# A change to a kernel

A Trainium2 kernel in Tile for eight cores. Each change is traced through the code before it is run; then its result is given, and at the end why.

## The inputs

From the reference program:

~~~python
kernel_name = 'mk_xattn_ffn_d1_seqx_r8_694b48'
~~~

The reference program's inputs, by name, type and shape, before any split over the cores:

~~~text
x: bfloat16 [8, 256, 128]
ctx_2048: bfloat16 [8, 512, 256]
L0_xattn_w_qkv: bfloat16 [384, 128]
L0_xattn_w_proj: bfloat16 [128, 128]
L0_xattn_b_proj: bfloat16 [128]
L0_ffn_conf_w: bfloat16 [8, 128]
L0_ffn_conf_b: bfloat16 [8]
L0_ffn_gate_w: bfloat16 [8, 512, 128]
L0_ffn_up_w: bfloat16 [8, 512, 128]
L0_ffn_down_w: bfloat16 [8, 128, 512]
L0_ffn_wealth: bfloat16 [8]
~~~

## The kernel

This version passes the check below. Lines that stand in the diff are not repeated here, as marked.

~~~python
from concourse import bass, mybir
from concourse.masks import make_identity
F32 = mybir.dt.float32
BF = mybir.dt.bfloat16
ACT = mybir.ActivationFunctionType
ALU = mybir.AluOpType
AX = mybir.AxisListType
ENG = mybir.EngineType
SAFE = 60.0
GROUPS = [list(range(8))]
def input_shard_spec():
    d = ("core_a", "core_b", "hbm")
    return {
        "x": (d, None, None),
        "ctx_2048": (d, None, None),
        "L0_ffn_gate_w": (d, None, None),
        "L0_ffn_up_w": (d, None, None),
        "L0_ffn_down_w": (d, None, None),
    }
def kernel(tc, ins, outs):
    nc = tc.nc
    out = outs[0]
    x, ctx = ins["x"], ins["ctx_2048"]
    NI = 2
    with (
# ... lines 26 to 34 stand in the diff
        nc.sync.dma_start(out=x_sb[:, 0, :], in_=x[0, 0:128, :])
        nc.sync.dma_start(out=wq_sb[:], in_=ins["L0_xattn_w_qkv"][:, :].rearrange("(t p) c -> p t c", p=128))
        nc.sync.dma_start(out=ctx_sb[:], in_=ctx[0].rearrange("(t p) c -> p t c", p=128))
        nc.sync.dma_start(out=x_sb[:, 1, :], in_=x[0, 128:256, :])
        gw_sb = cp.tile([128, 4, 128], BF, name="gw_sb")
        uw_sb = cp.tile([128, 4, 128], BF, name="uw_sb")
        dw_sb = cp.tile([128, 512], BF, name="dw_sb")
        nc.sync.dma_start(out=gw_sb[:], in_=ins["L0_ffn_gate_w"][0].rearrange("(t p) c -> p t c", p=128))
        nc.sync.dma_start(out=uw_sb[:], in_=ins["L0_ffn_up_w"][0].rearrange("(t p) c -> p t c", p=128))
        nc.sync.dma_start(out=dw_sb[:], in_=ins["L0_ffn_down_w"][0])
        wp_sb = cp.tile([128, 128], BF, name="wp_sb")
        nc.sync.dma_start(out=wp_sb[:], in_=ins["L0_xattn_w_proj"][:, :])
        cw_sb = cp.tile([8, 128], BF, name="cw_sb")
        nc.sync.dma_start(out=cw_sb[:], in_=ins["L0_ffn_conf_w"][:, :])
        bp_sb = cp.tile([128, 128], BF, name="bp_sb")
        nc.sync.dma_start(out=bp_sb[:], in_=ins["L0_xattn_b_proj"][:].partition_broadcast(128))
        cb_sb = cp.tile([1, 8], BF, name="cb_sb")
        nc.sync.dma_start(out=cb_sb[:], in_=ins["L0_ffn_conf_b"][:].unsqueeze(0))
        we_sb = cp.tile([128, 8], BF, name="we_sb")
        nc.sync.dma_start(out=we_sb[:], in_=ins["L0_ffn_wealth"][:].partition_broadcast(128))
        with tc.manual_schedule(engines={ENG.PE, ENG.Activation, ENG.DVE, ENG.Pool}):
            ident = cp.tile([128, 128], BF, name="ident")
            msk = cp.tile([128, 16], BF, name="msk")
            warm = cp.tile([128, 512], BF, name="warm")
            epst = cp.tile([128, 1], F32, name="epst")
            ones1 = cp.tile([1, 128], BF, name="ones1")
            hwe = cp.tile([128, 8], F32, name="hwe")
            neghalf = cp.tile([128, 1], F32, name="neghalf")
            vx = cp.tile([128, 6, 16, 9], BF, name="vx")
            iota8 = cp.tile([128, 8], F32, name="iota8")
            okt = cp.tile([16, 2], BF, name="okt")
            aT_fb = cp.tile([128, 256], BF, name="aT_fb")
            nc.vector.memset(warm[:], 0.0)
            nc.vector.memset(epst[:], 1e-5)
            wqm = cp.tile([128, 544], BF, name="wqm")
            nc.vector.memset(wqm[:], 0.0)
            qfull = cp.tile([128, 2, 16, 128], BF, name="qfull")
            nc.vector.memset(qfull[:, 0], 0.0)
            make_identity(nc, ident[:])
            nc.gpsimd.memset(msk[:], 1.0)
            nc.gpsimd.affine_select(out=msk[:], in_=msk[:], pattern=[[-8, 16]], base=0, channel_multiplier=1, compare_op=ALU.is_ge, fill=0.0)
            nc.gpsimd.affine_select(out=msk[:], in_=msk[:], pattern=[[8, 16]], base=7, channel_multiplier=-1, compare_op=ALU.is_ge, fill=0.0)
            nc.gpsimd.memset(neghalf[:], -0.5)
            nc.gpsimd.memset(ones1[:], 1.0)
            ones8 = cp.tile([128, 8], F32, name="ones8")
            nc.gpsimd.memset(ones8[:], 1.0)
            nc.gpsimd.memset(vx[:, :, :, 8:9], 1.0)
            nc.gpsimd.iota(iota8[:], pattern=[[1, 8]], base=0, channel_multiplier=0, allow_small_or_imprecise_dtypes=True)
            def ln_first(src):
                st = wp.tile([128, 6], F32, name="st")
                nc.vector.bn_stats(out=st[:], in_=src)
                return st
            def ln_second(st, act=False):
                mv = wp.tile([128, 2], F32, name="mv")
                rs = wp.tile([128, 1], F32, name="rs")
                nc.vector.bn_aggr(out=mv[:], in_=st[:])
                if act:
                    nc.scalar.activation(out=rs[:], in_=mv[:, 1:2], func=ACT.Sqrt, bias=epst[:])
                    nc.vector.reciprocal(out=rs[:], in_=rs[:])
                else:
                    nc.gpsimd.tensor_tensor(out=mv[:, 1:2], in0=mv[:, 1:2], in1=epst[:], op=ALU.add)
                    nc.gpsimd.tensor_tensor(out=rs[:], in0=mv[:, 1:2], in1=neghalf[:], op=ALU.pow)
                return mv, rs
            def ln_apply(src, dst, mv, rs):
                nc.vector.tensor_scalar(out=dst, in0=src, scalar1=mv[:, 0:1], scalar2=rs[:], op0=ALU.subtract, op1=ALU.mult)
            xn = cp.tile([128, 2, 128], BF, name="xn")
            wqT = cp.tile([128, 3, 128], BF, name="wqT")
            kT = cp.tile([128, 768], BF, name="kT")
            xnT = cp.tile([128, 256], BF, name="xnT")
# ... lines 104 to 114 stand in the diff
                for j in range(4):
                    nc.tensor.matmul(ps(j), wqm[:, j * 128:(j + 1) * 128], xnT[:, t * 128:(t + 1) * 128], start=True, stop=True)
                fills()
            def q_spread(t):
                for hq in range(4):
                    r = slice(hq * 32, hq * 32 + 32)
                    nc.vector.tensor_copy(out=qfull[r, t, hq * 4:hq * 4 + 4, :], in_=qblk[r, t])
# ... lines 122 to 129 stand in the diff
            nc.vector.tensor_copy(
                out=wqm[:].rearrange("p (j x) -> p j x", x=136)[:, :, 0:128].rearrange("p j (a b) -> p j a b", b=32)[:, :, :, 0:8],
                in_=ps[:, 0, :].rearrange("p (a j d) -> p j a d", j=4, d=8))
            st1 = ln_first(x_sb[:, 1, :])
            xn_transpose(0)
            for t in range(4):
                nc.tensor.transpose(psk[:, t, :], ctx_sb[:, t, 0:128], ident[:])
# ... lines 137 to 143 stand in the diff
            q_block(0, lambda j: psq[j // 2][:, (j % 2) * 128:(j % 2) * 128 + 128], q_fill0)
            ln_apply(x_sb[:, 1, :], xn[:, 1, :], mv1, rs1)
            q_spread(0)
            nc.gpsimd.memset(okt[:, 1:2], 1.0)
            nc.gpsimd.memset(qfull[:, 1], 0.0)
            nc.gpsimd.memset(aT_fb[:], 0.0)
            nc.gpsimd.tensor_copy(out=vx[:, 0:4, :, 0:8], in_=ctx_sb[:, :, 128:256].rearrange("p t (h d) -> p t h d", d=8))
            SC = 8 ** -0.5
            x1 = cp.tile([128, 2, 128], F32, name="x1")
            x2 = cp.tile([128, 2, 128], BF, name="x2")
            x2T = cp.tile([128, 256], BF, name="x2T")
            JOIN = (5, 6, 7)
            x2w = cp.tile([128, len(JOIN), 128], BF, name="x2w")
            x2wT = cp.tile([128, len(JOIN), 128], BF, name="x2wT")
            comb = cp.tile([128, 2, 8], F32, name="comb")
            xb = cp.tile([128, 2, 128], F32, name="xb")
            ob = cp.tile([128, 2, 128], BF, name="ob")
            wT = [cp.tile([128, 4, 128], BF, name=f"wT{j}") for j in range(3)]
            wall = [cp.tile([128, 8, 4, 128], BF, name=f"wall{j}") for j in range(3)]
            wpT = cp.tile([128, 128], BF, name="wpT")
            cwT = cp.tile([128, 8], BF, name="cwT")
# ... lines 165 to 171 stand in the diff
                        r = slice(hq * 32, hq * 32 + 32)
                        nc.tensor.matmul(sp[:, b, :], kT[r, kt * 128:(kt + 1) * 128], qblk[r, t, :, :].rearrange("p a b -> p (a b)"), start=True, stop=True)
                    else:
                        nc.tensor.matmul(sp[:, b, :], kT[:, kt * 128:(kt + 1) * 128],
                                         qfull[:, t, hq * 4:hq * 4 + 4, :].rearrange("p a b -> p (a b)"), start=True, stop=True)
            def s_exp(g):
                sp = sps.pop(g)
                pes[g] = pe = pp.tile([128, 2, 4, 128], BF, name="pe", tag="pe")
                nc.scalar.activation(out=pe[:].rearrange("p a b c -> p a (b c)"), in_=sp[:], func=ACT.Exp, scale=SC)
            def pv_unit(o, pe, j):
                for b in range(2):
                    u = 2 * j + b
                    kt, hq = u // 4, u % 4
                    for hh in range(4):
                        h = hq * 4 + hh
                        nc.tensor.matmul(o[:, h, :], pe[:, b, hh, :], vx[:, kt, h, :],
                                         start=(u == 0 and hh == 0), stop=(kt == 5), skip_group_check=True)
# ... lines 189 to 210 stand in the diff
                if j < 2:
                    nc.vector.tensor_copy(out=wT[j][:], in_=ps[:])
                else:
                    nc.vector.tensor_scalar(out=wT[j][:], in0=ps[:], scalar1=0.5, scalar2=None, op0=ALU.mult)
            def wgather():
                with tc.collective(replica_groups=GROUPS, shared_outs=[w[:] for w in wall], sems=3) as cc:
                    for j in range(3):
                        cc.remote_dma_broadcast_einops(
                            wall[j][:].rearrange("p r a b -> p r (a b)"), wT[j][:].rearrange("p a b -> p (a b)"), remote_sem=cc.sems[j], repeat="R p f -> S p R f")
# ... lines 220 to 226 stand in the diff
                nc.vector.tensor_copy(out=cwT[:], in_=ps[:, 1, 0:8])
                nc.gpsimd.tensor_scalar(out=hwe[:], in0=we_sb[:], scalar1=0.5, scalar2=None, op0=ALU.mult)
                for t in range(2):
                    nc.gpsimd.tensor_tensor(out=xb[:, t, :], in0=x_sb[:, t, :], in1=bp_sb[:], op=ALU.add)
            def chain(t, o):
                S = {}
                def d0():
                    rd = wp.tile([128, 16], F32, name="rd")
                    nc.vector.reciprocal(out=rd[:], in_=o[:, :, 8])
# ... lines 236 to 247 stand in the diff
                def p2b1():
                    S["st"] = ln_first(x1[:, t, :])
                def p2b2():
                    S["mv"], S["rs"] = ln_second(S["st"])
                def p2b():
                    p2b1()
                    p2b2()
# ... lines 255 to 265 stand in the diff
                    S["z"] = z = wp.tile([128, 8], F32, name="z")
                    nc.scalar.activation(out=z[:], in_=S["lg"][:], func=ACT.Tanh, scale=0.5)
                def p6a():
                    z = S["z"]
                    nc.vector.scalar_tensor_tensor(out=z[:], in0=z[:], scalar=1.0, in1=hwe[:], op0=ALU.add, op1=ALU.mult)
                    S["m8"] = m8 = wp.tile([128, 8], F32, name="m8")
                    nc.vector.max(out=m8[:], in_=z[:])
                def p6m():
                    z, m8 = S["z"], S["m8"]
                    S["mid"] = mid = wp.tile([128, 1], F32, name="mid")
                    nc.vector.tensor_scalar(out=mid[:], in0=m8[:, 0:1], scalar1=m8[:, 1:2], scalar2=-0.5, op0=ALU.add, op1=ALU.mult)
                def p6i():
                    z, m8 = S["z"], S["m8"]
                    S["i8"] = i8 = wp.tile([128, 8], mybir.dt.uint32, name="i8")
                    nc.vector.max_index(i8[:], m8[:], z[:])
                def p6b():
                    hot = wp.tile([128, 2, 8], F32, name="hot")
                    nc.vector.tensor_tensor(
                        out=hot[:], in0=iota8[:].unsqueeze(1).to_broadcast([128, 2, 8]),
                        in1=S["i8"][:, 0:2].unsqueeze(2).to_broadcast([128, 2, 8]), op=ALU.is_equal)
                    S["top"] = top = wp.tile([128, 8], F32, name="top")
                    nc.vector.tensor_tensor(out=top[:], in0=hot[:, 0, :], in1=hot[:, 1, :], op=ALU.add)
                def p6h():
                    S["hot"] = hot = wp.tile([128, 2, 8], F32, name="hot")
                    nc.vector.tensor_tensor(
                        out=hot[:], in0=iota8[:].unsqueeze(1).to_broadcast([128, 2, 8]),
                        in1=S["i8"][:, 0:2].unsqueeze(2).to_broadcast([128, 2, 8]), op=ALU.is_equal)
                def p7p():
                    hot, th = S["hot"], S["th"]
                    top = wp.tile([128, 8], F32, name="top")
                    nc.gpsimd.tensor_tensor(out=th[:], in0=th[:], in1=ones8[:], op=ALU.add)
                    nc.gpsimd.tensor_tensor(out=top[:], in0=hot[:, 0, :], in1=hot[:, 1, :], op=ALU.add)
                    nc.gpsimd.tensor_tensor(out=comb[:, t, :], in0=th[:], in1=top[:], op=ALU.mult)
                def x2_weigh():
# ... lines 300 to 352 stand in the diff
                hh = F[u]["hh"]
                for c in range(4):
                    h = hh[c // 2][:, c % 2, :] if isinstance(hh, list) else hh[:, c, :]
                    nc.tensor.matmul(dn[:], h, wall[2][:, e, c, :], start=(c == 0 and not (join and e != JOIN[0])), stop=(c == 3 and not (join and e != JOIN[-1])))
            def f_acc(u):
                t, e = u
                dn = F.pop(u)["dn"]
                if t == 0 or e not in JOIN:
                    sc = wp.tile([128, 128], F32, name="sc")
                    nc.scalar.activation(out=sc[:], in_=dn[:], func=ACT.Copy, scale=comb[:, t, e:e + 1])
# ... lines 363 to 384 stand in the diff
                with tc.collective(replica_groups=GROUPS, shared_outs=[every[:, t]], sems=1) as cc:
                    cc.remote_dma_broadcast_einops(every[:, t], ob[:, t, :], remote_sem=cc.sems[0], repeat="R p f -> S p R f")
                    cc.wait_inc(cc.sems[0], 16, acquire=[every[:, t]])
                nc.sync.dma_start(out=out[:, t * 128:(t + 1) * 128, :].rearrange("b p c -> p b c"), in_=every[:, t])
            sq = cp.tile([128, 1024], BF, name="sq")
            nmax = cp.tile([16, 4], F32, name="nmax")
            flag = cp.tile([1, 1], mybir.dt.int32, name="flag")
            af = cp.tile([128, 2, 16, 8], BF, name="af")
            def sq_ctx():
                nc.vector.tensor_tensor(out=sq[:, 0:512], in0=kT[:, 0:512], in1=kT[:, 0:512], op=ALU.mult)
            def sq_self():
# ... lines 396 to 413 stand in the diff
            def true_max_attention():
                for t in range(2):
                    with tc.For_i(0, 16) as h:
# ... lines 417 to 423 stand in the diff
                        nm = wp.tile([128, 1], F32, name="nm")
                        nc.vector.tensor_reduce(out=nm[:], in_=sf[:, 0:768], axis=AX.X, op=ALU.max)
# ... lines 426 to 432 stand in the diff
                        nc.vector.tensor_copy(out=pT[:], in_=pt[:])
                        of = sf[:, 768:777]
                        for kt in range(6):
                            nc.tensor.matmul(of, pT[:, kt, :], vx[:, kt, bass.ds(h, 1), :].rearrange("p a b -> p (a b)"), start=(kt == 0), stop=(kt == 5))
# ... lines 437 to 443 stand in the diff
                nc.vector.memset(qfull[:], 0.0)
                nc.vector.memset(vx[:, :, :, 0:8], 0.0)
                for pe in pes.values():
                    nc.vector.memset(pe[:], 1.0)
                for o in O.values():
                    nc.vector.memset(o[:], 0.0)
                for sp in sps.values():
                    nc.vector.memset(sp[:], 0.0)
            def do_if():
                fv = nc.values_load(flag[0:1, 0:1], min_val=0, max_val=1, skip_runtime_bounds_check_because="only whether it is zero is used")
                with tc.If(fv, preferred_fallthrough_block=False):
                    true_max_attention()
            O = {}
# ... lines 457 to 463 stand in the diff
                def f():
                    if t not in C:
                        C[t] = chain(t, O[t])
                    C[t][n]()
                return f
            def fn(f, *a):
                return lambda: f(*a)
            us = [(0, e) for e in range(8)]
            items = {
                0: [],
                1: [self_kq],
                2: [fn(wtrans, 1), self_v],
                3: [fn(wtrans, 2), wgather, sq_ctx],
                4: [sq_self, norm_ctx],
                5: [norm_self, fn(pv, 0), fn(pv, 1)],
                6: [fn(pv, 2), fn(pv, 3), norm_count, norm_flag],
                7: [fn(pv, 4)],
                8: [do_if, self_q1, fn(q_spread, 1), fn(pv, 5)],
                9: [fn(pv, 6), fn(pv, 7)],
                10: [fn(pv, 8), fn(pv, 9)],
                11: [small_trans, fn(pv, 10)],
                12: [fn(pv, 11), ch(0, "d0")],
                13: [ch(0, "p1"), fn(pv, 12)],
                14: [ch(0, "p2a"), ch(0, "p2b"), fn(pv, 13)],
                15: [ch(0, "p2c"), fn(pv, 14)],
                16: [fn(pv, 15)],
                17: [ch(0, "p3"), fn(pv, 16)],
                18: [fn(f_gu_, us[0]), ch(0, "p4"), fn(pv, 17)],
                19: [fn(f_silu, us[0], True), ch(0, "p5"), fn(f_mul, us[0], True), ch(0, "p6a"), ch(0, "p6m"), ch(0, "p6i"), ch(0, "p6b"), fn(pv, 18)],
                20: [fn(pv, 19), fn(f_gu_, us[1])],
                21: [fn(pv, 20)],
                22: [fn(f_silu, us[1], True), ch(0, "p7a"), ch(0, "p7b"), fn(f_mul, us[1], True), fn(f_down, us[0]), fn(pv, 21)],
                23: [fn(pv, 22), fn(f_gu_, us[2]), fn(pv, 23)],
            }
            s_mm(0)
            s_mm(1)
            wtrans(0)
            self_x()
            for g in range(24):
                s_exp(g)
                if g + 2 < 24:
                    s_mm(g + 2)
                for f in items[g]:
                    f()
            units = [(0, e) for e in range(NI, 8)] + [(1, e) for e in range(8)]
            n = len(units)
# ... lines 510 to 525 stand in the diff
            def hook(h):
                for c in h.get(k, ()):
                    ch(1, c)()
            for k in range(n + 1):
                hook(act)
                if k + 1 < n - 1:
                    f_silu(units[k + 1])
                elif k + 1 == n - 1:
                    f_last_silu(units[k + 1])
                if k == 0:
                    f_acc(us[1])
                if k >= LAG:
# ... lines 538 to 543 stand in the diff
                    f_last_mul(units[k])
                hook(dve)
                if k >= 1:
                    f_down(units[k - 1])
                hook(pe)
                if 1 <= k < LAG - 1:
# ... lines 550 to 559 stand in the diff
~~~

## The check

Each version is built for the chip and then run in the instruction-level simulator with its race detector on. The run must end, and the outputs must be finite and agree with the reference within bounds. A version can fail by a data race, a semaphore race, a deadlock, NaN or inf, wrong values, a read of memory that it has not written, or a refusal by the build. The simulator fills memory that was never written with NaN and refuses most reads of bytes that still belong to an earlier tile. Tile gives a tile its slot at its first write; tiles of one tag take their slots in the order in which the code first writes them, while other ready work may be reordered; a deadlock over slots is found when the kernel is built.

## Change 1, to the kernel above

~~~diff
--- before.py
+++ after.py
@@ -26,9 +26,19 @@
         tc.sbuf_pool(name="const", bufs=1) as cp,
         tc.sbuf_pool(name="work", bufs=3) as wp,
         tc.sbuf_pool(name="pexp", bufs=9) as pp,
-        tc.psum_pool(name="psS", bufs=3) as psS,
-        tc.psum_pool(name="psA", bufs=2) as psA,
+        tc.psum_pool(name="ps", bufs=1) as psp,
     ):
+        BANK = 2048
+        late = []
+        def s_tile(shape, dt, name):
+            return psp.tile(shape, dt, name=name, tag="s", bufs=3, offset=0)
+        def bank_tile(b, shape, dt, name):
+            return psp.tile(shape, dt, name=name, tag=f"b{b}", bufs=1, offset=b * BANK)
+        def a_tile(shape, dt, name):
+            if not late:
+                return psp.tile(shape, dt, name=name, tag="a", bufs=2, offset=6 * BANK)
+            late[0] += 1
+            return bank_tile(5 + late[0] % 3, shape, dt, name)
         x_sb = cp.tile([128, 2, 128], BF, name="x_sb")
         wq_sb = cp.tile([128, 3, 128], BF, name="wq_sb")
         ctx_sb = cp.tile([128, 4, 256], BF, name="ctx_sb")
@@ -104,11 +114,11 @@
             qT = cp.tile([128, 256], BF, name="qT")
             qblk = cp.tile([128, 2, 4, 128], BF, name="qblk")
             def warm_up(n):
-                ps = psS.tile([128, 2, 512], F32, name="wps", tag="s")
+                ps = s_tile([128, 2, 512], F32, "wps")
                 for i in range(n):
                     nc.tensor.matmul(ps[:, 0, :], warm[:, 0:128], warm[:], start=True, stop=True)
             def xn_transpose(t):
-                ps = psA.tile([128, 128], BF, name="pst", tag="a")
+                ps = a_tile([128, 128], BF, "pst")
                 nc.tensor.transpose(ps[:], xn[:, t, :], ident[:])
                 nc.vector.tensor_copy(out=xnT[:, t * 128:(t + 1) * 128], in_=ps[:])
             def q_block(t, ps, fills):
@@ -122,8 +132,8 @@
             warm_up(6)
             mv0, rs0 = ln_second(ln_first(x_sb[:, 0, :]), True)
             nc.scalar.preload_act_table_set("exp_and_others")
-            ps = psS.tile([128, 3, 128], BF, name="pst", tag="s")
-            psk = psS.tile([128, 4, 128], BF, name="pst", tag="s")
+            ps = s_tile([128, 3, 128], BF, "pst")
+            psk = s_tile([128, 4, 128], BF, "pst")
             for t in range(3):
                 nc.tensor.transpose(ps[:, t, :], wq_sb[:, t, :], ident[:])
             ln_apply(x_sb[:, 0, :], xn[:, 0, :], mv0, rs0)
@@ -137,7 +147,7 @@
             nc.scalar.copy(out=kT[:, 0:512], in_=psk[:].rearrange("p a b -> p (a b)"))
             mv1, rs1 = ln_second(st1)
             nc.vector.tensor_copy(out=wqT[:], in_=ps[:])
-            psq = [psA.tile([128, 512], F32, name="psq", tag="a") for _ in range(2)]
+            psq = [a_tile([128, 512], F32, "psq") for _ in range(2)]
             def q_fill0():
                 for b, e in ((0, nc.vector.tensor_copy), (1, nc.scalar.copy)):
                     e(out=qblk[:, 0, 2 * b:2 * b + 2, :], in_=psq[b][:, 0:256].rearrange("p (j c) -> p j c", c=128))
@@ -165,7 +175,7 @@
             sps, pes = {}, {}
             def s_mm(g):
                 t, j = divmod(g, 12)
-                sps[g] = sp = psS.tile([128, 2, 512], F32, name="sp", tag="s")
+                sps[g] = sp = s_tile([128, 2, 512], F32, "sp")
                 for b in range(2):
                     kt, hq = divmod(2 * j + b, 4)
                     if g < 2:
@@ -189,22 +199,22 @@
             def self_x():
                 xn_transpose(1)
             def self_kq():
-                qk = psA.tile([128, 2, 256], F32, name="qk", tag="a")
+                qk = a_tile([128, 2, 256], F32, "qk")
                 nc.tensor.matmul(qk[:, 0, :], wqT[:, 1, :], xnT[:], start=True, stop=True)
                 nc.tensor.matmul(qk[:, 1, :], wqT[:, 0, :], xnT[:], start=True, stop=True)
                 nc.vector.tensor_copy(out=kT[:, 512:768], in_=qk[:, 0, :])
                 nc.vector.tensor_copy(out=qT[:], in_=qk[:, 1, :])
             def self_q1():
-                psq = psA.tile([128, 4, 128], F32, name="psq", tag="a")
+                psq = a_tile([128, 4, 128], F32, "psq")
                 q_block(1, lambda j: psq[:, j, :], lambda: nc.vector.tensor_copy(out=qblk[:, 1], in_=psq[:]))
             def self_v():
-                vs = psA.tile([128, 2, 128], F32, name="vs", tag="a")
+                vs = a_tile([128, 2, 128], F32, "vs")
                 for t in range(2):
                     nc.tensor.matmul(vs[:, t, :], xnT[:, t * 128:(t + 1) * 128], wqT[:, 2, :], start=True, stop=True)
                 nc.vector.tensor_copy(out=vx[:, 4:6, :, 0:8], in_=vs[:].rearrange("p t (h d) -> p t h d", d=8))
             def wtrans(j):
                 srcw = (gw_sb, uw_sb, dw_sb)[j]
-                ps = psA.tile([128, 4, 128], BF, name="pst", tag="a")
+                ps = a_tile([128, 4, 128], BF, "pst")
                 for t in range(4):
                     s = srcw[:, t, :] if j < 2 else srcw[:, t * 128:(t + 1) * 128]
                     nc.tensor.transpose(ps[:, t, :], s, ident[:])
@@ -220,7 +230,7 @@
                     for j in range(3):
                         cc.wait_inc(cc.sems[j], 16, acquire=[wall[j][:]])
             def small_trans():
-                ps = psA.tile([128, 2, 128], BF, name="pst", tag="a")
+                ps = a_tile([128, 2, 128], BF, "pst")
                 nc.tensor.transpose(ps[:, 0, :], wp_sb[:], ident[:])
                 nc.tensor.transpose(ps[:, 1, 0:8], cw_sb[:], ident[0:8, 0:8])
                 nc.vector.tensor_copy(out=wpT[:], in_=ps[:, 0, :])
@@ -236,12 +246,12 @@
                     S["a"] = a = wp.tile([128, 16, 8], BF, name="a")
                     nc.vector.tensor_tensor(out=a[:], in0=o[:, :, 0:8], in1=rd[:].unsqueeze(2).to_broadcast([128, 16, 8]), op=ALU.mult)
                 def p1():
-                    ps = psA.tile([128, 128], BF, name="pst", tag="a")
+                    ps = a_tile([128, 128], BF, "pst")
                     nc.tensor.transpose(ps[:], S["a"][:].rearrange("p h d -> p (h d)"), ident[:])
                     S["aT"] = aT = wp.tile([128, 128], BF, name="aT")
                     nc.vector.tensor_copy(out=aT[:], in_=ps[:])
                 def p2a():
-                    pj = psA.tile([128, 128], F32, name="pj", tag="a")
+                    pj = a_tile([128, 128], F32, "pj")
                     nc.tensor.matmul(pj[:], aT_fb[:, t * 128:(t + 1) * 128], wpT[:], start=True, stop=False)
                     nc.tensor.matmul(pj[:], S["aT"][:], wpT[:], start=False, stop=True)
                     nc.vector.tensor_tensor(out=x1[:, t, :], in0=pj[:], in1=xb[:, t, :], op=ALU.add)
@@ -255,11 +265,11 @@
                 def p2c():
                     ln_apply(x1[:, t, :], x2[:, t, :], S["mv"], S["rs"])
                 def p3():
-                    ps = psA.tile([128, 128], BF, name="pst", tag="a")
+                    ps = a_tile([128, 128], BF, "pst")
                     nc.tensor.transpose(ps[:], x2[:, t, :], ident[:])
                     nc.vector.tensor_copy(out=x2T[:, t * 128:(t + 1) * 128], in_=ps[:])
                 def p4():
-                    S["lg"] = lg = psA.tile([128, 8], F32, name="lg", tag="a")
+                    S["lg"] = lg = a_tile([128, 8], F32, "lg")
                     nc.tensor.matmul(lg[:], ones1[:], cb_sb[:], start=True, stop=False)
                     nc.tensor.matmul(lg[:], x2T[:, t * 128:(t + 1) * 128], cwT[:], start=False, stop=True)
                 def p5():
@@ -300,53 +310,66 @@
                     for i, e in enumerate(JOIN):
                         nc.vector.tensor_scalar(out=x2w[:, i, :], in0=x2[:, t, :], scalar1=comb[:, t, e:e + 1], scalar2=None, op0=ALU.mult)
                 def x2_turn():
-                    ps = psA.tile([128, 4, 128], BF, name="pst", tag="a")
+                    ps = a_tile([128, 4, 128], BF, "pst")
                     for i in range(len(JOIN)):
                         nc.tensor.transpose(ps[:, i, :], x2w[:, i, :], ident[:])
-                    nc.vector.tensor_copy(out=x2wT[:], in_=ps[:, 0:len(JOIN), :])
+                    S["xw"] = ps
+                def x2_back():
+                    nc.vector.tensor_copy(out=x2wT[:], in_=S["xw"][:, 0:len(JOIN), :])
                 def p7a():
                     S["th"] = th = wp.tile([128, 8], F32, name="th8")
                     nc.scalar.activation(out=th[:], in_=S["z"][:], func=ACT.Tanh, bias=S["mid"][:])
                 def p7b():
                     nc.vector.scalar_tensor_tensor(out=comb[:, t, :], in0=S["th"][:], scalar=1.0, in1=S["top"][:], op0=ALU.add, op1=ALU.mult)
-                return dict(d0=d0, p1=p1, p2a=p2a, p2b=p2b, p2b1=p2b1, p2b2=p2b2, p2c=p2c, p3=p3, p4=p4, p5=p5, p6a=p6a, p6m=p6m, p6i=p6i, p6h=p6h, p7p=p7p, x2_weigh=x2_weigh, x2_turn=x2_turn, p6b=p6b, p7a=p7a, p7b=p7b)
+                return dict(d0=d0, p1=p1, p2a=p2a, p2b=p2b, p2b1=p2b1, p2b2=p2b2, p2c=p2c, p3=p3, p4=p4, p5=p5, p6a=p6a, p6m=p6m, p6i=p6i, p6h=p6h, p7p=p7p, x2_weigh=x2_weigh, x2_turn=x2_turn, x2_back=x2_back, p6b=p6b, p7a=p7a, p7b=p7b)
             def tokens(t, e, half):
                 if half == 1 and t == 1 and e in JOIN:
                     return x2wT[:, JOIN.index(e), :]
                 return x2T[:, t * 128:(t + 1) * 128]
             def f_gu(t, e):
-                gu = psS.tile([128, 2, 4, 128], F32, name="gu", tag="s")
+                gu = s_tile([128, 2, 4, 128], F32, "gu")
                 for half in range(2):
                     for c in range(4):
                         nc.tensor.matmul(gu[:, half, c, :], wall[half][:, e, c, :], tokens(t, e, half), start=True, stop=True)
                 return gu
             F = {}
             def f_gu_(u):
-                F[u] = {"gu": f_gu(*u)}
+                t, e = u
+                gu = f_gu(t, e)
+                F[u] = {"ga": gu[:, 0], "up": gu[:, 1]}
+            GATE, UP = (2, 0), (3, 1, 4)
+            def f_gu1(i):
+                t, e = u = units[i]
+                ga = bank_tile(GATE[(i - 1) % 2], [128, 4, 128], F32, "ga")
+                up = bank_tile(UP[(i - 1) % 3], [128, 4, 128], F32, "up")
+                for half, ps in enumerate((ga, up)):
+                    for c in range(4):
+                        nc.tensor.matmul(ps[:, c, :], wall[half][:, e, c, :], tokens(t, e, half), start=True, stop=True)
+                F[u] = {"ga": ga[:], "up": up[:]}
             def f_silu(u, tanh=False):
                 F[u]["sil"] = sil = wp.tile([128, 4, 128], BF, name="sil")
                 if tanh:
-                    nc.scalar.activation(out=sil[:], in_=F[u]["gu"][:, 0], func=ACT.Tanh, scale=0.5)
+                    nc.scalar.activation(out=sil[:], in_=F[u]["ga"], func=ACT.Tanh, scale=0.5)
                 else:
-                    nc.scalar.activation(out=sil[:], in_=F[u]["gu"][:, 0], func=ACT.Silu)
+                    nc.scalar.activation(out=sil[:], in_=F[u]["ga"], func=ACT.Silu)
             def f_mul(u, tanh=False, part=(0, 1)):
-                gu, sil = F[u]["gu"], F[u]["sil"]
+                ga, up, sil = F[u]["ga"], F[u]["up"], F[u]["sil"]
                 if tanh and 0 in part:
                     F[u]["th"] = th = wp.tile([128, 4, 128], BF, name="th")
-                    nc.vector.scalar_tensor_tensor(out=th[:], in0=sil[:], scalar=1.0, in1=gu[:, 0], op0=ALU.add, op1=ALU.mult)
+                    nc.vector.scalar_tensor_tensor(out=th[:], in0=sil[:], scalar=1.0, in1=ga, op0=ALU.add, op1=ALU.mult)
                 if tanh and 1 in part:
                     F[u]["hh"] = hh = wp.tile([128, 4, 128], BF, name="hh")
-                    nc.vector.scalar_tensor_tensor(out=hh[:], in0=gu[:, 1], scalar=0.5, in1=F[u]["th"][:], op0=ALU.mult, op1=ALU.mult)
+                    nc.vector.scalar_tensor_tensor(out=hh[:], in0=up, scalar=0.5, in1=F[u]["th"][:], op0=ALU.mult, op1=ALU.mult)
                 if not tanh:
                     F[u]["hh"] = hh = wp.tile([128, 4, 128], BF, name="hh")
-                    nc.vector.tensor_tensor(out=hh[:], in0=gu[:, 1], in1=sil[:], op=ALU.mult)
+                    nc.vector.tensor_tensor(out=hh[:], in0=up, in1=sil[:], op=ALU.mult)
             def f_down(u):
                 t, e = u
                 join = t == 1 and e in JOIN
                 if join and e != JOIN[0]:
                     dn = F["join"]
                 else:
-                    dn = psA.tile([128, 128], F32, name="dn", tag="a")
+                    dn = a_tile([128, 128], F32, "dn")
                 if join:
                     F["join"] = dn
                 F[u]["dn"] = dn
@@ -363,22 +386,17 @@
                     nc.gpsimd.tensor_tensor(out=(x1 if e < 7 else ob)[:, t, :], in0=sc[:], in1=x1[:, t, :], op=ALU.add)
                 elif e == JOIN[-1]:
                     nc.vector.tensor_tensor(out=ob[:, t, :], in0=dn[:], in1=x1[:, t, :], op=ALU.add)
-            def f_last_gu(u):
-                t, e = u
-                ga = psS.tile([128, 4, 128], F32, name="ga", tag="s")
-                up = psS.tile([128, 4, 128], F32, name="up", tag="s")
-                sil = wp.tile([128, 4, 128], BF, name="sil")
-                for half, ps in enumerate((ga, up)):
-                    for c in range(4):
-                        nc.tensor.matmul(ps[:, c, :], wall[half][:, e, c, :], tokens(t, e, half), start=True, stop=True)
-                F[u] = {"ga": ga, "up": up, "sil": sil}
             def f_last_silu(u):
-                nc.scalar.activation(out=F[u]["sil"][:], in_=F[u]["ga"][:], func=ACT.Silu)
+                F[u]["sil"] = []
+                for c in (0, 2):
+                    sil = wp.tile([128, 2, 128], BF, name=f"sil{c}")
+                    nc.scalar.activation(out=sil[:], in_=F[u]["ga"][:, c:c + 2], func=ACT.Silu)
+                    F[u]["sil"].append(sil)
             def f_last_mul(u):
                 F[u]["hh"] = []
                 for c in (0, 2):
                     hh = wp.tile([128, 2, 128], BF, name=f"hh{c}")
-                    nc.vector.tensor_tensor(out=hh[:], in0=F[u]["up"][:, c:c + 2], in1=F[u]["sil"][:, c:c + 2], op=ALU.mult)
+                    nc.vector.tensor_tensor(out=hh[:], in0=F[u]["up"][:, c:c + 2], in1=F[u]["sil"][c // 2][:], op=ALU.mult)
                     F[u]["hh"].append(hh)
             every = cp.tile([128, 2, 8, 128], BF, name="every")
             def send(t):
@@ -396,18 +414,18 @@
                 nc.vector.tensor_tensor(out=sq[:, 512:768], in0=kT[:, 512:768], in1=kT[:, 512:768], op=ALU.mult)
                 nc.vector.tensor_tensor(out=sq[:, 768:1024], in0=qT[:], in1=qT[:], op=ALU.mult)
             def norm_ctx():
-                pn = psA.tile([16, 512], F32, name="pn", tag="a")
+                pn = a_tile([16, 512], F32, "pn")
                 nc.tensor.matmul(pn[:], msk[:], sq[:, 0:512], start=True, stop=True)
                 nc.vector.tensor_reduce(out=nmax[:, 0:1], in_=pn[:], axis=AX.X, op=ALU.max)
             def norm_self():
-                pn = psA.tile([16, 2, 256], F32, name="pn", tag="a")
+                pn = a_tile([16, 2, 256], F32, "pn")
                 nc.tensor.matmul(pn[:].rearrange("p a b -> p (a b)"), msk[:], sq[:, 512:1024], start=True, stop=True)
                 nc.vector.tensor_reduce(out=nmax[:, 1:3], in_=pn[:], axis=AX.X, op=ALU.max)
                 nc.vector.scalar_tensor_tensor(out=nmax[:, 3:4], in0=nmax[:, 0:1], scalar=nmax[:, 1:2], in1=nmax[:, 2:3], op0=ALU.max, op1=ALU.mult)
                 nc.vector.tensor_scalar(out=okt[:, 0:1], in0=nmax[:, 3:4], scalar1=8.0 * SAFE * SAFE, scalar2=None, op0=ALU.is_le)
             pfs = {}
             def norm_count():
-                pfs[0] = pf = psA.tile([1, 1], F32, name="pf", tag="a")
+                pfs[0] = pf = a_tile([1, 1], F32, "pf")
                 nc.tensor.matmul(pf[:], okt[:, 0:1], okt[:, 1:2], start=True, stop=True)
             def norm_flag():
                 nc.vector.tensor_scalar(out=flag[:], in0=pfs[0][:], scalar1=15.5, scalar2=None, op0=ALU.is_lt)
@@ -417,7 +435,7 @@
                         ql_t = wp.tile([128, 128], BF, name="ql")
                         nc.vector.tensor_tensor(out=ql_t[:], in0=qT[:, t * 128:(t + 1) * 128], in1=msk[:, bass.ds(h, 1)].to_broadcast([128, 128]), op=ALU.mult)
                         ql = ql_t[:]
-                        sp = psS.tile([128, 2, 512], F32, name="sp", tag="s")
+                        sp = s_tile([128, 2, 512], F32, "sp")
                         sf = sp[:].rearrange("p a b -> p (a b)")
                         nc.tensor.matmul(sf[:, 0:512], ql, kT[:, 0:512], start=True, stop=True)
                         nc.tensor.matmul(sf[:, 512:768], ql, kT[:, 512:768], start=True, stop=True)
@@ -426,7 +444,7 @@
                         nc.vector.tensor_scalar(out=nm[:], in0=nm[:], scalar1=-SC, scalar2=None, op0=ALU.mult)
                         pq = wp.tile([128, 768], BF, name="pq")
                         nc.scalar.activation(out=pq[:], in_=sf[:, 0:768], func=ACT.Exp, scale=SC, bias=nm[:])
-                        pt = psA.tile([128, 6, 128], BF, name="pt", tag="a")
+                        pt = a_tile([128, 6, 128], BF, "pt")
                         for kt in range(6):
                             nc.tensor.transpose(pt[:, kt, :], pq[:, kt * 128:(kt + 1) * 128], ident[:])
                         pT = wp.tile([128, 6, 128], BF, name="pT")
@@ -437,7 +455,7 @@
                         rf = wp.tile([128, 1], F32, name="rf")
                         nc.vector.reciprocal(out=rf[:], in_=of[:, 8:9])
                         nc.vector.tensor_scalar(out=af[:, t, bass.ds(h, 1), :].rearrange("p a b -> p (a b)"), in0=of[:, 0:8], scalar1=rf[:], scalar2=None, op0=ALU.mult)
-                    pt = psA.tile([128, 128], BF, name="pt", tag="a")
+                    pt = a_tile([128, 128], BF, "pt")
                     nc.tensor.transpose(pt[:], af[:, t].rearrange("p h d -> p (h d)"), ident[:])
                     nc.vector.tensor_copy(out=aT_fb[:, t * 128:(t + 1) * 128], in_=pt[:])
                 nc.vector.memset(kT[:], 0.0)
@@ -457,7 +475,7 @@
             def pv(g):
                 t, j = divmod(g, 12)
                 if j == 0:
-                    O[t] = psA.tile([128, 16, 9], F32, name="o", tag="a")
+                    O[t] = a_tile([128, 16, 9], F32, "o")
                 pv_unit(O[t], pes.pop(g), j)
             C = {}
             def ch(t, n):
@@ -510,16 +528,18 @@
             f_silu(units[0], True)
             f_acc(us[0])
             ch(1, "d0")()
-            f_gu_(units[1])
+            f_gu1(1)
             f_mul(units[0], True, (0,))
             f_down(us[1])
             ch(1, "p1")()
-            f_gu_(units[2])
+            f_gu1(2)
             f_mul(units[0], True, (1,))
             ch(1, "p2a")()
+            late.append(-1)
             act = {6: ["p7a", "p7p"]}
             act_late = {4: ["p5", "p6a", "p6m"]}
-            dve = {1: ["p2b"], 3: ["p2c"], 5: ["p6i", "p6h"], 7: ["x2_weigh"]}
+            dve_early = {3: ["p2c"]}
+            dve = {1: ["p2b"], 5: ["p6i", "p6h"], 7: ["x2_weigh"], 9: ["x2_back"]}
             pe = {4: ["p4"]}
             pe_late = {3: ["p3"], 8: ["x2_turn"]}
             LAG = 6
@@ -538,6 +558,7 @@
                     f_acc(units[k - 2])
                     if k - 2 == 5:
                         send(0)
+                hook(dve_early)
                 if 0 < k < n - 1:
                     f_mul(units[k])
                 elif k == n - 1:
@@ -550,10 +571,8 @@
                     f_acc(units[k - 1])
                 hook(act_late)
                 if k >= 1:
-                    if k + 2 < n - 1:
-                        f_gu_(units[k + 2])
-                    elif k + 2 == n - 1:
-                        f_last_gu(units[n - 1])
+                    if k + 2 < n:
+                        f_gu1(k + 2)
                 hook(pe_late)
             f_acc(units[n - 1])
             send(1)
~~~

### Trace

1. Inventory, in diff order.
 - The pools `psS`/`psA` become one pool, `ps`. Tag `s` has 3 slots of 4 KiB from offset 0 (banks 0-5). Tag `a` has 2 slots from `6 * BANK` (banks 6, 7). Tags `b0`..`b7` hold one bank each and lie over the same bytes.
 - Most hunks only rename an allocation to `s_tile` or `a_tile`.
 - `x2_turn` is split and `x2_back` takes its copy.
 - `f_gu_` now stores the views `ga`/`up`; `f_gu1` uses GATE and UP banks.
 - `f_last_gu` goes; `f_last_silu` makes two tiles, `sil0` and `sil2`, and `f_last_mul` reads them.
 - The tail gains `late.append(-1)`, `dve_early` and `dve[9]`, and calls `f_gu1`.

2. Space. The `s` slot maximum is `[128,2,4,128]` F32 or `[128,2,512]` F32, 4096 bytes, so 3 slots end at 12288 = `6 * BANK`. The largest `a` tile is 2048 bytes (`psq`, `pn`), so two slots end at 16384, the partition's 16 KiB. `ga` and `up` are 4*128*4 = 2048 bytes, one bank each. A 128-column matmul stays in its bank. In SBUF, `sil0` and `sil2` add 2*3*512 bytes, which is small.

3. Names. `late` is an empty list until `late.append(-1)`, so `if not late` selects tag `a` before it. Afterwards the first `late[0] += 1` gives 0, hence bank 5, then 6, 7, 5. `units` is bound before the first `f_gu1(1)`. `F[u]["ga"]` is a view in both producers, and `ga[:]` sliced again in `f_last_silu` is legal. `f_down` keeps its `isinstance(hh, list)` branch, and `hh` is a list of two `[128,2,128]` tiles. No name is left without a producer.

4. Operands. The `tanh` form reads `sil` from SBUF and `ga` from PSUM, then `up` from PSUM and `th` from SBUF: one PSUM tensor per VectorE instruction. The Trainium skill's PSUM page warns that a second PSUM tensor would read as zeros; here there is none.

5. Gate banks by trip. n = 6 + 8 = 14, and `f_gu1(i)` for i ≥ 3 runs at k = i-2.
 - i=1: ga 2, up 3. i=2: ga 0, up 1. i=3 (k=1): ga 2, up 4. i=4 (k=2): ga 0, up 3. i=5 (k=3): ga 2, up 1.
 - Gate reuse: i takes the bank of i-2, whose SiLU `f_silu(units[k + 1])` was issued at k = i-3, one trip earlier.
 - Up reuse: i takes the bank of i-3, whose multiply `f_mul(units[k])` was issued at k = i-3, also one trip earlier.
 - Middle, i=8 (k=6): ga 0, last read by `f_silu` of unit 6 at k=5; up 3, by `f_mul` of unit 5 at k=5.
 - Last, i=13 (k=11): ga 2 from unit 11 (SiLU k=10), up 1 from unit 10 (multiply k=10).
 Each last reader precedes the new writer in code order, so waiting for release cannot close a cycle in these trips.

6. The late `a` ring, one bank per tile.
 - k=1 dn u0 bank 5; k=2 dn u1 bank 6; k=3 dn u2 bank 7, p3 bank 5; k=4 dn u3 bank 6, `lg` bank 7; k=5 dn u4 bank 5.
 - k=6 dn u5 bank 6; k=7 dn u6 bank 7; k=8 dn u7 bank 5, `x2_turn` bank 6; k=9 dn u8 bank 7; k=10 dn u9 bank 5; k=11 dn u10 bank 6; k=12 the joint dn bank 7.
 - Accumulations: units 0-3 in trips 1-4, unit 4 at k=6, then unit k-2. So u4 frees bank 5 at k=6, before k=8; u5 frees bank 6 at k=7, before `x2_turn`; u6 frees bank 7 at k=8, before k=9; u7 frees 5 at k=9; u8 frees 7 at k=10.
 - `lg` is read by `p5` at k=4, before bank 7 is wanted at k=7. `x2_back` at k=9 frees bank 6 before k=11.
 Three banks suffice with the readers where they are.

7. Does the hand-over strand an older tag `a` tile? `pj` is read by the add in `p2a`, before the switch. The down result of us[1] is read by `f_acc(us[1])` at k=0. Banks 6 and 7 are next written at k=2 and k=3. That closes it.

8. Is `x2wT` written before use? `tokens` reads it for unit 11, (1,5), in `f_gu1(11)` at k=9. `hook(dve)` with `x2_back` comes earlier in that trip, and `x2_turn` ran at k=8 after `x2_weigh` at k=7. Likewise `p2c` in `dve_early` at k=3 precedes `p3`, and `p2b` at k=1 precedes both. `x2T` for t=1 is wanted first by `p4` at k=4. Order holds.

9. The remaining place is the join of tag `s` with the fixed banks. Unit 0's `gu` (us[2]) is still live at `f_gu1(1)`: its part 0 multiply follows that call, and part 1 follows `f_gu1(2)`. Which slot does it hold?
 - In slot 2 (banks 4, 5), banks 2, 3, 0, 1 are free of it, and bank 4 (k=1) and bank 5 (dn u0, k=1) come after both parts.
 - In slot 0, `f_gu1(2)` waits for part 1. VectorE reaches it after the p1 copy, whose transpose precedes `f_gu1(2)` on TensorE. No cycle.
 - In slot 1, bank 3 in `f_gu1(1)` waits for part 1, which is behind the p1 copy, whose transpose is behind `f_gu1(1)`: a deadlock.

10. Slot by free pool: wps, pst and psk take 0, 1, 2, and sp0 takes 0. The two sp tiles of the If find one free slot, that of sp8, and return it, so they do not shift the rotation if the oldest free slot is taken. us[0] then takes the class of sp18, the same as sp0; sp21 takes sp19's and sp23 sp21's. The slot freed first for us[2] is sp22's, of class 0 or 2. If sp1 got slot 1, that is slot 0 or 2, both safe. A strict rotation counting the If tiles would number us[2] as 31, giving slot 1. The printed lines do not fix the choice; UP's third entry, 4, and late bank 5 fit slot 2.

11. Older `s` tiles: sp23 is read by `s_exp(23)` and us[1]'s `gu` by `f_mul` in item 22, both before `f_gu1(1)`. The overlap of tags by `offset` rests on release and dependency tracking by address; nothing printed contradicts it. Bank-mates are never two live tiles in the loop, so no same-bank access by two engines arises except through a tracked tile.

12. Weighing. Capacity, names, loop reuse and data order all close. The riskiest access is the write of banks 2 and 3 in `f_gu1(1)` while unit 0's `gu` lives; `GATE, UP = (2, 0), (3, 1, 4)` closes it if that `gu` is in slot 2 (or 0). The residual risk is a build-time deadlock from slot 1, then a refusal of overlapping offsets. The forecast is a pass.

Verdict before the run: it passes the check (chance of passing: 71 in 100).

### Result

The version deadlocked.

~~~text
concourse.bass_interp.DeadlockException: Deadlock detected!
Tile ga_827 (needed by I-829, InstMatmult from kernel.py::347) is waiting for a slot of tag 'b2' of pool 'ps' (bufs=1); live tiles on the bytes of that tag's free slots: gu_801.
If tiles on the same bytes must be live at the same time, give one of them other bytes, for example with offset= or a larger ring window.
Core 0, ins I-830, InstMatmult from kernel.py::347 deadlocked waiting for instruction I-829, InstMatmult from kernel.py::347 to start in instruction I-830
Core 0, ins I-831, InstMatmult from kernel.py::347 deadlocked waiting for instruction I-830, InstMatmult from kernel.py::347 to start in instruction I-831
Core 0, ins I-835, InstMatmult from kernel.py::347 deadlocked waiting for instruction I-834, InstMatmult from kernels/tile_own_d
~~~

## Trying a fix

Step 9 of the trace found this fault as its slot 1 case, and step 10 left the slot open. `ga_827`, tag `b2`, is the gate tile of `f_gu1(1)`, with I-829 its first matmul; the live `gu_801` is unit 0's, so it holds banks 2 and 3. The last line is cut.

~~~diff
--- before.py
+++ after.py
@@ -39,5 +39,5 @@
                 return psp.tile(shape, dt, name=name, tag="a", bufs=2, offset=6 * BANK)
             late[0] += 1
-            return bank_tile(5 + late[0] % 3, shape, dt, name)
+            return bank_tile((3, 6, 7)[late[0] % 3], shape, dt, name)
         x_sb = cp.tile([128, 2, 128], BF, name="x_sb")
         wq_sb = cp.tile([128, 3, 128], BF, name="wq_sb")
@@ -338,5 +338,5 @@
                 gu = f_gu(t, e)
                 F[u] = {"ga": gu[:, 0], "up": gu[:, 1]}
-            GATE, UP = (2, 0), (3, 1, 4)
+            GATE, UP = (4, 0), (5, 1, 2)
             def f_gu1(i):
                 t, e = u = units[i]
~~~

`f_gu1(1)` takes banks 4 and 5 and `f_gu1(2)` banks 0 and 1, all clear of `gu_801`. Banks 2 and 3 are first rewritten at k=1, after both multiply parts. The eight banks stay distinct, and the reuse distances of steps 5 and 6 are unchanged because two bank pairs only trade places. No earlier allocation moves, so the slot should hold. The remaining risk is a later fault that this deadlock hid, likely in the hand-over of overlapping tags. Chance of passing: 87 in 100.

The patched version passed the check.

The pass bears out that with banks 4, 5, 0 and 1 given to the first two `f_gu1` calls nothing there waits for unit 0's `gu`. It cures the fault, adds no ordering and keeps all of the change. The bank tuples and the `(3, 6, 7)` ring ran together, so neither is proven alone. The printed lines show no second place to mend, and the patched version was not run on a chip.

## Why change 1 failed

The deciding rule comes from the message: even a free slot of a tag can be given out only when no live tile of another tag is on its bytes. Here `gu_801` lives until part 1 of unit 0's multiply. Under `manual_schedule`, VectorE reaches that part only after the copy of `p1`, and the transpose that the copy reads stands behind the matmuls of `f_gu1(1)` on TensorE. Those matmuls wait for `gu_801` to be released, which closes the cycle. Before the change, unit 0's tile and the two that follow it all came from tag `s` of `psS`. Its three slots let both later tiles take slots whose readers came earlier in the code.

On a chip. The build stops while the instructions are being ordered, so no program exists and nothing reaches a chip.

The trace in hindsight. Step 9 reached the cycle but left it conditional on slot 1, and it named only bank 3, though `ga` in bank 2 is asked for first. Step 10 went wrong. It rested "slot 0 or 2, both safe" on "If sp1 got slot 1", which it did not show. It then took "UP's third entry, 4, and late bank 5 fit slot 2" as support, which reads the author's intention as evidence of the layout.

Every `s_tile` call was printed: `wps`, two `pst`, 24 `sp`, two more `sp` from `for t in range(2)` in `true_max_attention`, and three `gu` before the first `f_gu1`. Written out in first-write order from 0, the count ends at 31, and 31 mod 3 is 1. That a strict ring applies is not shown; the message fixes only the bytes. Step 12 rested the pass on slot 2 or 0, the case it had not shown.

The late ring of step 6 recounts correctly, and it holds in the patched version with bank 3 in place of bank 5. Step 5 has the right trips and last readers but swaps two up banks: `UP[(i - 1) % 3]` gives bank 1 for i=8 (and for unit 5) and bank 3 for i=13 (and for unit 10), not 3 and 1. Its conclusion about reuse still holds.

To carry over. When fixed-bank tags are laid over a tag of several slots, follow every tile of that tag in first-write order, those in `If` bodies included, by free pool as in step 10, and check which banks each one still live may hold. Then check whether any reader that must release it can run only after the instruction that wants those banks, through engine order or data. A reader that is merely later in the code closes no cycle, as the slot 0 case of step 9 shows. The slots so found rest on which slot was freed first, so they are to be checked against the bytes that a message names.
